# A change to a kernel

A Trainium2 kernel in raw Bass. Each change is traced through the code before it is run; then its result is given, and at the end why.

## The inputs

The reference program's inputs, by name, type and shape:

~~~text
x: float32 [32, 64, 256]
ctx_512: float32 [32, 1601, 64]
L0_xattn_Wq: float32 [256, 256]
L0_xattn_Wkv_expand: float32 [512, 64]
L0_xattn_Wout: float32 [256, 256]
L0_attn_Wq: float32 [256, 2048]
L0_attn_Wk: float32 [256, 512]
L0_attn_Wv: float32 [256, 512]
L0_attn_Wo: float32 [2048, 256]
L0_ffn_norm_w: float32 [256]
L0_ffn_w_gv: float32 [2048, 256]
L0_ffn_w_out: float32 [256, 1024]
~~~

## The kernel

This version passes the check below. Parts that the changes do not touch are left out, as marked.

~~~python
from contextlib import ExitStack
import numpy as np
import concourse.bass as bass
from concourse import mybir
F32 = mybir.dt.float32
F32R = mybir.dt.float32r
BF16 = mybir.dt.bfloat16
ALU = mybir.AluOpType
ACT = mybir.ActivationFunctionType
AX = mybir.AxisListType
ADD_ALL = bass.bass_isa.ReduceOp.add
P = 128
BATCH, SQ, D = 32, 64, 256
L = 64
ROWS = BATCH * SQ
TILES = ROWS // P
CT = 4
CHUNKS = TILES // CT
CR = CT * P
CB = CR // SQ
KD = D // P
XH, XD = 16, 16
OCT = 8
XV = XD + 1
AH, AG, AD = 16, 4, 128
PAIRS = AH // 2
GH = AH // AG
FH = 4 * D
FK = FH // P
HALF = FH // 2
EPS = 1e-5
QB = 127.0
H0_MAX, H1_MAX, STEP, INV, WORTH = 0, 1, 2, 4, 6
ROUND = 1.5 * 2.0 ** 23
PIECE = 512
U = 4
AHEAD = 3
FACTORS = 3
def build(nc, x, ctxT, x_wqT, x_wkT, x_wvT, x_woutT, a_wq, a_wk, a_wv, a_wo, f_norm, f_wgvT, f_woutT,
          c_ident, c_causal, c_cosq, c_cosk, out):
    es = ExitStack()
    with es:
        def sb(name, shape, dt=F32):
            return es.enter_context(nc.sbuf_tensor(name, shape, dt))
        def sem(name):
            return es.enter_context(nc.semaphore(name))
        xres = sb("xres", [P, TILES, D])
# ... lines 48 to 83 left out
        with ExitStack() as p1:
            def sb1(name, shape, dt=F32):
                return p1.enter_context(nc.sbuf_tensor(name, shape, dt))
# ... lines 87 to 97 left out
        with ExitStack() as p2:
            def sb2(name, shape, dt=F32):
                return p2.enter_context(nc.sbuf_tensor(name, shape, dt))
# ... lines 101 to 107 left out
        with ExitStack() as p3:
            def sb3(name, shape, dt=F32):
                return p3.enter_context(nc.sbuf_tensor(name, shape, dt))
# ... lines 111 to 114 left out
        psum = es.enter_context(nc.psum_tensor("psum", [P, 8, 512], F32))
# ... lines 116 to 118 left out
        s_wq = sem("cross_wq_loaded")
# ... lines 120 to 124 left out
        s_out = sem("output_stored")
        s_norm = sem("norm_weights_loaded")
        s_fpiece = sem("mlp_slice_loaded")
        s_lower = sem("lower_halves_zero")
        s_power = sem("scalars_set")
        s_kzero = [sem(f"block_diagonal_k_zero{i}") for i in range(2)]
        s_vone = sem("block_diagonal_v_steps")
        s_set_dve = sem("vector_set_up")
        s_split = sem("attention_weights_split")
        s_psplit = sem("pool_split_steps")
        s_abs = sem("mlp_weights_summed")
        s_tot = sem("mlp_weight_totals")
        s_scale = sem("mlp_weight_scales")
# ... lines 138 to 142 left out
        s_rstd = sem("rstd_ready")
        p1_hn = sem("p1_rows_normalised")
# ... lines 145 to 154 left out
        p1_s = sem("p1_scores_ready")
# ... lines 156 to 213 left out
        p3_y = sem("p3_output_ready")
        qT1 = qT_sb[:, :].rearrange("p (m r) -> p m r", m=KD)
        qT2 = qT_sb[:, :].rearrange("p (e b q) -> p e b q", e=2, b=CB)
        xwq_raw = pT_sb[:, 0, 0:KD * D].rearrange("p (k n) -> p k n", k=KD)
# ... lines 218 to 224 left out
        def bank(i, n=1):
            return psum[:, i:i + n, :].rearrange("p b n -> p (b n)")
        def f32(ap):
            return ap.bitcast(F32)
# ... lines 229 to 231 left out
        out_d = out.rearrange("(t p) c -> p t c", p=P)
        def has(c, o):
            return not isinstance(c, int) or 0 <= c * CT + o < TILES
        def attended(c, i, first):
            if i < 2:
                return [] if first else [(c - 1, AG - 1, 2 * (i % 2) + k) for k in range(2)]
            return [(c, i // 2 - 1, 2 * (i % 2) + k) for k in range(2)]
        def projected(c, i, first):
            if i < 4 and first:
                return [], []
            b, g = (c - 1, AG - 2 + i // 2) if i < 4 else (c, i // 2 - 2)
            h = GH * g + 2 * (i % 2)
            return ([(b, h), (b, h + 1)], []) if i == 3 else ([(b, h)], [(b, h + 1)])
        def steps(c):
            peeled = isinstance(c, int)
            return range(-AHEAD - 1 if peeled and c == 0 else 0, CT + 2 if peeled and c == CHUNKS - 1 else CT)
        def rows_bank(c, o):
            return 6 if has(c, o - 1) else 3
        def k_on_p(w):
            return w.rearrange("(k p) n -> p k n", p=P)
        gv_flat = f_wgvT.rearrange("(p k) n -> p (k n)", p=P)
        fo_flat = f_woutT.rearrange("(p k) n -> p (k n)", p=P)
        wq_d, wk_d, wv_d, wo_d, gv_d, fo_d = (k_on_p(w) for w in (a_wq, a_wk, a_wv, a_wo, f_wgvT, f_woutT))
        def cols(dram, sbuf_list, k, n0):
            return dram[:, k, n0:n0 + PIECE], [t[:, k, n0:n0 + PIECE] for t in sbuf_list]
# ... lines 257 to 259 left out
        N_Q_K_V = len(att_pieces)
# ... lines 261 to 266 left out
        N_ATT, N_MLP = len(att_pieces), len(mlp_pieces)
        def transpose(dst, src, idn):
            return nc.tensor.matmul(dst, src, idn, start=True, stop=True, is_transpose=True)
        block = es.enter_context(nc.Block())
        @block.sync
        def _(sp):
            for c in range(CHUNKS):
                sp.dma_start(xres[:, c * CT:(c + 1) * CT, :],
                             x_d[:, c * CT:(c + 1) * CT, :]).then_inc(s_x[c], 16)
            def load_piece(i):
                if i >= 2:
                    sp.wait_ge(s_pieceused, i - 1)
                dst, src = stage[:, i % 2, :], (att_pieces + mlp_pieces)[i][0]
                if len(src.shape) == 3:
                    dst = dst.rearrange("p (k n) -> p k n", k=src.shape[1])
                sp.dma_start(dst, src).then_inc(s_piece[i % 2], 16)
            def spread_k(c, half):
                bs = slice(half * CB // 2, (half + 1) * CB // 2)
                for h in range(OCT):
                    rows = slice(h * XD, (h + 1) * XD)
                    sp.dma_start(kbd[rows, bs, :, h, :], kraw[rows, bs, :, :]).then_inc(p1_kbd[half], 16)
            load_piece(0)
            load_piece(1)
            sp.wait_ge(p1_ke, 1)
            for half in range(2):
                sp.wait_ge(s_kzero[half], 1)
                spread_k(0, half)
            for i in range(2, 5):
                load_piece(i)
            for c in range(1, CHUNKS):
                sp.wait_ge(p1_ke, c + 1)
                sp.wait_ge(p1_s, c * CT - 2)
                spread_k(c, 0)
                load_piece(5 * c)
                load_piece(5 * c + 1)
                sp.wait_ge(p1_s, c * CT)
                spread_k(c, 1)
                for i in range(5 * c + 2, 5 * c + 5):
                    load_piece(i)
            for i in range(N_ATT, N_ATT + N_MLP):
                load_piece(i)
            sp.wait_ge(p1_x, TILES)
            sp.dma_start(norm_w[:, :], f_norm.to_broadcast([P, D])).then_inc(s_norm, 16)
            with sp.Fori(0, CHUNKS) as it:
                sp.wait_ge(p3_y, it * CT + CT)
                sp.dma_start(out_d[:, bass.ds(it * CT, CT), :],
                             xres[:, bass.ds(it * CT, CT), :]).then_inc(s_out, 16)
            sp.wait_ge(s_out, 16 * CHUNKS)
        @block.gpsimd
        def _(pool):
            nc.gpsimd.memset(kbd[:, CB // 2:CB, :, :, :], 0.0).then_inc(s_kzero[1], 1)
            pool.wait_ge(s_power, 1)
            def inv_root(use, c, ready, n_uses=1):
                pool.wait_ge(s_mv, ready)
                sl = slice(c * CT, (c + 1) * CT)
                nc.gpsimd.tensor_tensor(rstd[:, use:use + n_uses, sl], veps[:, use:use + n_uses, sl],
                                        power[:, 0:n_uses * CT].rearrange("p (u t) -> p u t", u=n_uses),
                                        ALU.pow).then_inc(s_rstd, 1)
            def split(i):
                hi, lo = att_pieces[i][1]
                pool.wait_ge(s_piece[i % 2], 16 * (i // 2 + 1))
                nc.gpsimd.tensor_scalar(hi, stage[:, i % 2, :], 1.0, None, ALU.mult).then_inc(s_psplit, 1)
                pool.wait_ge(s_psplit, i + 1)
                nc.gpsimd.tensor_tensor(lo, stage[:, i % 2, :], f32(hi), ALU.subtract).then_inc(s_pieceused, 1)
            inv_root(0, 0, 1)
            for c in range(CHUNKS):
                for i in range(5 * c, 5 * c + 5):
                    split(i)
                    if i == 5 * c + 1 and c + 1 < CHUNKS:
                        inv_root(0, c + 1, max(2 * c, 1) + 1)
                    if i == 5 * c + 3 and c > 0:
                        inv_root(1, c - 1, 2 * c + 1 + (c + 1 < CHUNKS))
            pool.wait_ge(s_abs, 2 * CHUNKS)
            nc.gpsimd.partition_all_reduce(wtot[:, :, :].rearrange("p w c -> p (w c)"),
                                           wabs[:, :, :].rearrange("p w c -> p (w c)"),
                                           P, ADD_ALL).then_inc(s_tot, 1)
            inv_root(1, CHUNKS - 1, 2 * CHUNKS)
            pool.wait_ge(s_scale, 1)
            for i, (src, (dst,), which) in enumerate(mlp_pieces):
                n, b = N_ATT + i, (N_ATT + i) % 2
                pool.wait_ge(s_piece[b], 16 * (n // 2 + 1))
                st = stage[:, b, :]
                nc.gpsimd.tensor_scalar(st, st, winv[:, which:which + 1], 1.0,
                                        ALU.mult, ALU.min).then_inc(s_pq, 1)
                pool.wait_ge(s_pq, 2 * i + 1)
                nc.gpsimd.tensor_scalar(st, st, -1.0, ROUND, ALU.max, ALU.add).then_inc(s_pq, 1)
                pool.wait_ge(s_pq, 2 * i + 2)
                nc.gpsimd.tensor_scalar(dst, st, -ROUND, None, ALU.add).then_inc(s_pieceused, 1)
            for c in range(CHUNKS - 1):
                inv_root(2, c, 2 * CHUNKS + c + 1, n_uses=2)
            pool.wait_ge(s_norm, 16)
            for t in range(TILES):
                i = t % 2
                if t == AHEAD + 2:
                    inv_root(2, CHUNKS - 1, 3 * CHUNKS, n_uses=2)
                pool.wait_ge(p3_n, t + 1)
                nc.gpsimd.tensor_tensor(u_sb[:, t % U, :], u_sb[:, t % U, :], norm_w[:, :],
                                        ALU.mult).then_inc(p3_u, 1)
                nc.gpsimd.tensor_scalar(ln_sb[:, i, :], xres[:, t, :], mv[:, t, 0:1], rstd[:, 2, t:t + 1],
                                        ALU.subtract, ALU.mult).then_inc(p3_r, 1)
                pool.wait_ge(p3_r, 2 * t + 1)
                nc.gpsimd.tensor_tensor(xres[:, t, :], xres[:, t, :], ln_sb[:, i, :],
                                        ALU.add).then_inc(p3_r, 1)
        @block.scalar
        def _(act):
            def load_ctx(c):
                act.dma_start(ctx_c[0:L, :], ctxT[:, bass.ds(c * CR, CR)]).then_inc(s_ctx, 16)
            load_ctx(0)
            act.dma_start(xwk[0:L, :], x_wkT).then_inc(s_wk, 16)
            act.dma_start(ident[:, :], c_ident).then_inc(s_ident, 16)
            act.dma_start(xwq_raw, k_on_p(x_wqT)).then_inc(s_wq, 16)
            for dst, src in ((causal, c_causal), (cosq, c_cosq), (cosk, c_cosk)):
                act.dma_start(dst[:, :], src).then_inc(s_const, 16)
            act.dma_start(xwv[0:L, :], x_wvT).then_inc(s_w1, 16)
            act.dma_start(xwout[:, :, :], k_on_p(x_woutT)).then_inc(s_w1, 16)
            nc.scalar.preload_act_table(ACT.Exp)
            def k_front(c, banks=2):
                act.wait_ge(p1_k, c + 1)
                nc.scalar.copy(kraw[:, :, :, :].rearrange("p b m k -> p m b k"),
                               bank(banks, 2).rearrange("p (m b k) -> p m b k", m=KD, b=CB)).then_inc(p1_ke, 1)
            def h_front(c):
                act.wait_ge(p1_hT, c + 1)
                nc.scalar.copy(hT_hi[:, :, :], bank(2, 2)).then_inc(p1_hi, 1)
            def h_front_2(c, banks=0):
                act.wait_ge(p2_hT, c + 1)
                nc.scalar.copy(hT_hi[:, :, :], bank(banks, 2)).then_inc(p2_hi, 1)
            def q_front(c):
                act.wait_ge(p1_q, c + 1)
                nc.scalar.mul(qT_sb[:, :], bank(2, 2), XD ** -0.5).then_inc(p1_qe, 1)
            def evacuate_probs(c, o):
                act.wait_ge(p1_pT, c * CT + o + 1)
                nc.scalar.copy(pT_sb[:, o % 2, :], bank(4, 2)).then_inc(p1_pe, 1)
            def evacuate_oT(c, o):
                act.wait_ge(p1_oT, c * CT + o + 1)
                nc.scalar.copy(xoT[:, :, :], psum[:, 7, D:2 * D]).then_inc(p1_oe, 1)
            def phase_1(c, more):
                for j in range(CT):
                    if has(c, j - 2):
                        evacuate_oT(c, j - 2)
                    if has(c, j - 1):
                        evacuate_probs(c, j - 1)
                    act.wait_ge(p1_sh, c * CT + j + 1)
                    nc.scalar.activation(sc_sb[:, j % 2, :], sc_sb[:, j % 2, :],
                                         ACT.Exp).then_inc(p1_p, 1)
                    if j == 1 and more:
                        for half in range(2):
                            act.wait_ge(p1_kbd[half], (c + 1) * OCT * 16)
                        k_front(c + 1)
                    if j == 2 and more:
                        h_front(c + 1)
                    if j == 1 and not more:
                        h_front_2(0, banks=2)
                    if j == 3 and more:
                        q_front(c + 1)
                    if j == 0 and more:
                        act.wait_ge(p1_v, c + 1)
                        load_ctx(c + 1)
                    if j == 0:
                        if has(c, -1):
                            act.wait_ge(s_abs, c * 2)
                        for w, flat in zip(w_slices, (gv_flat, fo_flat)):
                            n = w.shape[1]
                            act.dma_start(w, flat[:, bass.ds(c * n, n)]).then_inc(s_fpiece, 16)
                    if j == 2:
                        act.wait_ge(s_fpiece, c * 32 + 32)
                        for i, w in enumerate(w_slices):
                            nc.scalar.activation(w, w, ACT.Abs,
                                                 accum_out=wabs[:, i, bass.ds(c, 1)]).then_inc(s_abs, 1)
            k_front(0, banks=0)
            h_front(0)
            q_front(0)
            phase_1(0, True)
            with act.Fori(1, CHUNKS - 1) as it:
                phase_1(it, True)
            phase_1(CHUNKS - 1, False)
            evacuate_oT(CHUNKS - 1, CT - 2)
            evacuate_probs(CHUNKS - 1, CT - 1)
            evacuate_oT(CHUNKS - 1, CT - 1)
            def v_front(c, j):
                act.wait_ge(p2_v, c * CT + j + 1)
                for e in range(2):
                    rows = slice(e * SQ, (e + 1) * SQ)
                    last = nc.scalar.copy(vpad[rows, e, j, :], psum[rows, j % 2, :])
                last.then_inc(p2_ve, 1)
            def evacuate_o(c, g, t):
                act.wait_ge(p2_o, (c * AG + g) * CT + t + 1)
                nc.scalar.copy(oT_hi[:, g % 2, :, t * P:(t + 1) * P].rearrange("p h (b q) -> p h b q", b=2),
                               bank(4 + t % 2).rearrange("p (b h q) -> p h b q", b=2, h=GH)
                               ).then_inc(p2_oh, 1)
            def evacuate_yT(c):
                act.wait_ge(p2_y, c + 1)
                nc.scalar.copy(yT_sb[:, :, :], bank(6, 2)).then_inc(p2_ye, 1)
# ... lines 459 to 550 left out
        def _(dve):
            nc.vector.memset(xwk[L:P, :], 0.0)
            nc.vector.memset(xwv[L:P, :], 0.0)
            nc.vector.memset(ctx_c[L:P, :], 0.0).then_inc(s_lower, 1)
            nc.vector.memset(round_bias[:, :], ROUND)
            nc.vector.memset(unround_bias[:, :], -ROUND)
            nc.vector.memset(power[:, :], -0.5).then_inc(s_power, 1)
            nc.vector.memset(kbd[:, 0:CB // 2, :, :, :], 0.0).then_inc(s_kzero[0], 1)
            def chunk_stats(use, first, n):
                for j in range(CT):
                    nc.vector.bn_stats(bn[:, j, :], xres[:, first + j, :]).then_inc(s_stat, 1)
                dve.wait_ge(s_stat, n * 2 * CT + CT)
                nc.vector.memset(carrier[:, 0:1], 0.0)
                for j in range(CT):
                    nc.vector.bn_aggr(mv_c[:, j, :], bn[:, j, :]).then_inc(s_stat, 1)
                dve.wait_ge(s_stat, (n + 1) * 2 * CT)
                last = nc.vector.tensor_scalar(veps[:, use, bass.ds(first, CT)], mv_c[:, :, 1],
                                               1.0, EPS, ALU.mult, ALU.add)
                if use == 2:
                    nc.vector.tensor_scalar(veps[:, 3, bass.ds(first, CT)], mv_c[:, :, 1],
                                            1.0 + EPS, EPS * EPS, ALU.mult, ALU.add)
                nc.vector.tensor_scalar(mv[:, bass.ds(first, CT), :], mv_c[:, :, :],
                                        1.0, None, ALU.mult).then_inc(s_mv, 1)
            def normalise(use, it, done):
                for j in range(CT):
                    nc.vector.tensor_scalar(hn[:, j, :], xres[:, it * CT + j, :],
                                            mv[:, it * CT + j, 0:1], rstd[:, use, bass.ds(it * CT + j, 1)],
                                            ALU.subtract, ALU.mult).then_inc(done, 1)
            def per_head(ap, n):
                return ap.unsqueeze(2).to_broadcast([P, ap.shape[1], n])
            def low_half(hi_ready, lo_ready, banks, c):
                dve.wait_ge(hi_ready, c + 1)
                nc.vector.tensor_tensor(hT_lo[:, :, :].rearrange("p k r -> p (k r)"), bank(banks, 2),
                                        f32(hT_hi[:, :, :]).rearrange("p k r -> p (k r)"),
                                        ALU.subtract).then_inc(lo_ready, 1)
            def v_front(c):
                dve.wait_ge(p1_v, c + 1)
                for e in range(2):
                    rows = slice(e * SQ, (e + 1) * SQ)
                    last = nc.vector.tensor_copy(
                        vbd[rows, :, :, e, 0:XD],
                        psum[rows, 2:4, :].rearrange("p c (b g v) -> p (c b) g v", b=CB // 2, g=OCT))
                last.then_inc(p1_ve, 1)
            def normalise_o(c, o):
                n, i = c * CT + o, o % 2
                pv = psum[:, 6, 0:XH * XV].rearrange("p (h v) -> p h v", h=XH)
                dve.wait_ge(p1_o, n + 1)
                nc.vector.reciprocal(small[:, 2 + i, :], pv[:, :, XD]).then_inc(p1_rc, 1)
                dve.wait_ge(p1_rc, n + 1)
                nc.vector.tensor_tensor(on_sb[:, i, :].rearrange("p (h v) -> p h v", h=XH),
                                        pv[:, :, 0:XD], per_head(small[:, 2 + i, :], XD),
                                        ALU.mult).then_inc(p1_on, 1)
            def add_cross(c, o):
                n = c * CT + o
                dve.wait_ge(p1_y, n + 1)
                nc.vector.tensor_tensor(xres[:, n, :], xres[:, n, :], psum[:, 7, 0:D],
                                        ALU.add).then_inc(p1_x, 1)
            def new_rows_stats(c, n):
                dve.wait_ge(p1_x, c * CT + CT)
                nc.vector.memset(carrier[:, 1:2], 0.0)
                chunk_stats(1, c * CT, n)
            def per_batch(cos):
                return cos[:, :].unsqueeze(1).to_broadcast([P, CB, SQ])
            def evacuate_k(c, g, banks=0):
                dve.wait_ge(p2_k, c * AG + g + 1)
                nc.vector.tensor_tensor(kT[:, g, :].rearrange("p (b k) -> p b k", b=CB),
                                        bank(banks + g % 2).rearrange("p (b k) -> p b k", b=CB),
                                        per_batch(cosk), ALU.mult).then_inc(p2_ke, 1)
            def evacuate_q(c, h):
                dve.wait_ge(p2_q, c * AH + h + 1)
                nc.vector.tensor_tensor(qT2[:, h % 2, :, :],
                                        bank(h % 2).rearrange("p (b k) -> p b k", b=CB),
                                        per_batch(cosq), ALU.mult).then_inc(p2_qe, 1)
            def phase_1(c, more):
                first = not has(c, -1)
                for j in range(CT):
                    n, i = c * CT + j, j % 2
                    s = sc_sb[:, i, :].rearrange("p (h k) -> p h k", h=XH)
                    ps = bank(0, 2).rearrange("p (h k) -> p h k", h=XH)
                    dve.wait_ge(p1_s, n + 1)
                    nc.vector.tensor_reduce(small[:, i, :], ps, AX.X, ALU.max).then_inc(p1_mx, 1)
                    dve.wait_ge(p1_mx, n + 1)
                    nc.vector.tensor_tensor(s, ps, per_head(small[:, i, :], SQ),
                                            ALU.subtract).then_inc(p1_sh, 1)
                    if j == 0 and more:
                        chunk_stats(0, c * CT + CT, 1 if first else 2 * c)
                    if j == 2 and more:
                        low_half(p1_hi, p1_lo, 2, c + 1)
                    if j == 1 and not more:
                        low_half(p2_hi, p2_lo, 2, 0)
                    if has(c, j - 1):
                        normalise_o(c, j - 1)
                    if j == 0:
                        v_front(c)
                    if has(c, j - 2):
                        add_cross(c, j - 2)
                    if j == 1 and more:
                        dve.wait_ge(s_rstd, 2 if first else 2 * c + 1)
                        normalise(0, c + 1, p1_hn)
                    if j == 0 and not more:
                        dve.wait_ge(s_rstd, CHUNKS)
                        normalise(1, 0, p2_hn)
                    if j >= 2 and not more:
                        evacuate_k(0, 2 * j - 4, banks=2)
                        evacuate_k(0, 2 * j - 3, banks=2)
                    if j == 2 and not first:
                        new_rows_stats(c - 1, 2 * c + 1 if more else 2 * c)
            dve.wait_ge(s_x[0], 16)
            chunk_stats(0, 0, 0)
            dve.wait_ge(s_wq, 16)
            nc.vector.tensor_copy(xwq_hi[:, :, :], xwq_raw).then_inc(s_set_dve, 1)
            dve.wait_ge(s_set_dve, 1)
            nc.vector.tensor_tensor(xwq_lo[:, :, :], xwq_raw, f32(xwq_hi[:, :, :]),
                                    ALU.subtract).then_inc(s_set_dve, 1)
            dve.wait_ge(s_rstd, 1)
            normalise(0, 0, p1_hn)
            dve.wait_ge(s_ident, 16)
            nc.vector.tensor_copy(ident_bf[:, :], ident[:, :])
            dve.wait_ge(s_const, 16 * 3)
            nc.vector.tensor_copy(causal_bf[:, :].rearrange("p (h k) -> p h k", h=OCT),
                                  causal[:, :].unsqueeze(1).to_broadcast([P, OCT, SQ])).then_inc(s_set_dve, 1)
            low_half(p1_hi, p1_lo, 2, 0)
            nc.vector.memset(vbd[:, :, :, :, :], 0.0).then_inc(s_vone, 1)
            dve.wait_ge(s_vone, 1)
            nc.vector.memset(vbd[0:SQ, :, :, 0, XD:XV], 1.0)
            nc.vector.memset(vbd[SQ:P, :, :, 1, XD:XV], 1.0).then_inc(s_vone, 1)
            for c in range(1, CHUNKS):
                dve.wait_ge(s_x[c], 16)
                nc.vector.memset(carrier[:, 4 + c:5 + c], 0.0)
            phase_1(0, True)
            with dve.Fori(1, CHUNKS - 1) as it:
                phase_1(it, True)
            phase_1(CHUNKS - 1, False)
            evacuate_q(0, 0)
            normalise_o(CHUNKS - 1, CT - 1)
            add_cross(CHUNKS - 1, CT - 2)
            evacuate_q(0, 1)
            add_cross(CHUNKS - 1, CT - 1)
            def o_low(c, g, t):
                dve.wait_ge(p2_oh, (c * AG + g) * CT + t + 1)
                def rows(ap):
                    return ap[:, g % 2, :, t * P:(t + 1) * P].rearrange("p h (b q) -> p h b q", b=2)
                nc.vector.tensor_tensor(rows(oT_lo),
                                        bank(4 + t % 2).rearrange("p (b h q) -> p h b q", b=2, h=GH),
                                        f32(rows(oT_hi)), ALU.subtract).then_inc(p2_ol, 1)
            def weight_scales():
                dve.wait_ge(s_tot, 1)
                nc.vector.tensor_reduce(wmean[:, :], wtot[:, :, :], AX.X, ALU.add).then_inc(s_set_dve, 1)
                dve.wait_ge(s_set_dve, 5)
                for i, n in enumerate((2 * FH * D, FH * D)):
                    last = nc.vector.tensor_scalar(wscale[:, i:i + 1], wmean[:, i:i + 1], 1.0 / n, 1e-5,
                                                   ALU.mult, ALU.max)
                last.then_inc(s_set_dve, 1)
                dve.wait_ge(s_set_dve, 6)
                nc.vector.reciprocal(winv[:, :], wscale[:, :]).then_inc(s_scale, 1)
            def update_residual(c, y_banks=6):
                dve.wait_ge(p2_yt, c + 1)
                for j in range(CT):
                    n = c * CT + j
                    nc.vector.tensor_tensor(xres[:, n, :], xres[:, n, :],
                                            psum[:, y_banks + j // 2, (j % 2) * D:(j % 2 + 1) * D],
                                            ALU.add).then_inc(p2_x, 1)
                dve.wait_ge(p2_x, c * CT + CT)
                nc.vector.memset(carrier[:, 2:3], 0.0)
                chunk_stats(2, c * CT, c + 2 * CHUNKS)
            def phase_3(c, part):
                def centre_rows(o):
                    t = c * CT + o
                    dve.wait_ge(s_rstd, c + o // CT + 2 * CHUNKS + 1)
                    if has(c, o - U):
                        dve.wait_ge(p3_t, t - U + 1)
                    nc.vector.tensor_scalar(u_sb[:, o % U, :], xres[:, t, :], mv[:, t, 0:1],
                                            rstd[:, 3, bass.ds(t, 1)], ALU.subtract,
                                            ALU.mult).then_inc(p3_n, 1)
                def rows_max(o):
                    t = c * CT + o
                    dve.wait_ge(p3_u, t + 1)
                    nc.vector.tensor_reduce(rowf[:, (o - AHEAD) % U, STEP:STEP + 1], u_sb[:, o % U, :],
                                            AX.X, ALU.max, apply_absolute_value=True).then_inc(p3_um, 1)
# ... lines 730 to 783 left out
            def phase_2(c, first, more):
                s = s2_sb.rearrange("p (b k) -> p b k", b=CB)
                ps = bank(3).rearrange("p (b k) -> p b k", b=CB)
                for i in range(PAIRS):
                    n = c * PAIRS + i
                    filled = first and i < 4
                    if filled:
                        evacuate_q(c, 2 * i + 2)
                    dve.wait_ge(p2_s, n + 1)
                    nc.vector.tensor_reduce(small[:, 4, 0:CB], ps, AX.X, ALU.max).then_inc(p2_mx, 1)
                    dve.wait_ge(p2_mx, n + 1)
                    nc.vector.tensor_tensor(s, ps, per_head(small[:, 4, 0:CB], SQ),
                                            ALU.subtract).then_inc(p2_sh, 1)
                    if i < PAIRS - 1 and not filled:
                        evacuate_q(c, 2 * i + 2)
                    elif i == PAIRS - 1 and more:
                        evacuate_k(c + 1, 0)
                    dve.wait_ge(p2_e, n + 1)
                    nc.vector.tensor_reduce(small[:, 5, 0:CB], s, AX.X, ALU.add).then_inc(p2_rs, 1)
                    dve.wait_ge(p2_rs, 2 * n + 1)
                    nc.vector.reciprocal(small[:, 6, 0:CB], small[:, 5, 0:CB]).then_inc(p2_rs, 1)
                    dve.wait_ge(p2_rs, 2 * n + 2)
                    nc.vector.tensor_tensor(s, s, per_head(small[:, 6, 0:CB], SQ),
                                            ALU.mult).then_inc(p2_p, 1)
                    weighted = attended(c, i, first)
                    for b, g, t in weighted[:1]:
                        o_low(b, g, t)
                    if i < PAIRS - 1:
                        evacuate_q(c, 2 * i + 3)
                    elif more:
                        evacuate_k(c + 1, 1)
                    for b, g, t in weighted[1:]:
                        o_low(b, g, t)
                    if i == 3 and not first:
                        update_residual(c - 1)
                    if first and i == 0:
                        new_rows_stats(CHUNKS - 1, 2 * CHUNKS - 1)
                    if first and i == 1:
                        nc.vector.memset(vpad[SQ:P, 0, :, :], 0.0)
                        nc.vector.memset(vpad[0:SQ, 1, :, :], 0.0).then_inc(s_set_dve, 1)
                    if first and i == 3:
                        weight_scales()
                    if more and i == PAIRS - 3:
                        if first:
                            dve.wait_ge(s_rstd, 2 * CHUNKS)
                        normalise(1, c + 1, p2_hn)
                    if not more and i >= PAIRS - AHEAD - 1:
# ... lines 831 to 851 left out
        def _(pe):
            def three_passes(dst, w_hi, w_lo, m_hi, m_lo, k, nk=KD):
                nc.tensor.matmul(dst, w_hi, m_hi, start=k == 0, stop=False)
                nc.tensor.matmul(dst, w_lo, m_hi, start=False, stop=False)
                return nc.tensor.matmul(dst, w_hi, m_lo, start=False, stop=k == nk - 1)
# ... lines 857 to 863 left out
            def k_front(c, banks=2):
                pe.wait_ge(s_ctx, c * 16 + 16)
                for m in range(KD):
                    last = nc.tensor.matmul(bank(banks + m), xwk[:, m * P:(m + 1) * P], ctx_c[:, :],
                                            start=True, stop=True)
                last.then_inc(p1_k, 1)
            def v_front(c):
                w_par = xwv[:, :].rearrange("p (g e v) -> p e g v", e=2, v=XD)
                for b in range(CB):
                    for e in range(2):
                        last = nc.tensor.matmul(
                            psum[e * SQ:(e + 1) * SQ, 2 + b // 4, (b % 4) * P:(b % 4 + 1) * P],
                            ctx_c[:, b * SQ:(b + 1) * SQ], w_par[:, e, :, :], start=True, stop=True,
                            skip_group_check=True)
                last.then_inc(p1_v, 1)
# ... lines 879 to 886 left out
            def transpose_probs(c, o):
                n = c * CT + o
                pe.wait_ge(p1_p, n + 1)
                if has(c, o - 1):
                    pe.wait_ge(p1_pe, n)
                for g in range(OCT):
                    last = transpose(psum[:, 4 + g // 4, (g % 4) * P:(g % 4 + 1) * P],
                                     sc_sb[:, o % 2, g * P:(g + 1) * P], ident[:, :])
                last.then_inc(p1_pT, 1)
            def attend(c, o):
                n = c * CT + o
                pe.wait_ge(p1_pe, n + 1)
                if o == 0:
                    pe.wait_ge(p1_ve, c + 1)
                if has(c, o - 1):
                    pe.wait_ge(p1_on, n)
                for g in range(OCT):
                    for e in range(2):
                        last = nc.tensor.matmul(
                            psum[e * SQ:(e + 1) * SQ, 6, g * 2 * XV:(g + 1) * 2 * XV],
                            pT_sb[:, o % 2, g * P + e * SQ:g * P + (e + 1) * SQ],
                            vbd[:, 2 * (o % CT) + e, g, :, :].rearrange("p e v -> p (e v)"),
                            start=True, stop=True, skip_group_check=True)
                last.then_inc(p1_o, 1)
            def transpose_o(c, o):
                n = c * CT + o
                pe.wait_ge(p1_on, n + 1)
                if has(c, o - 1):
                    pe.wait_ge(p1_x, n)
                for k in range(KD):
                    last = transpose(psum[:, 7, D + k * P:D + (k + 1) * P],
                                     on_sb[:, o % 2, k * P:(k + 1) * P], ident[:, :])
                last.then_inc(p1_oT, 1)
            def project(c, o):
                pe.wait_ge(p1_oe, c * CT + o + 1)
                for k in range(KD):
                    last = nc.tensor.matmul(psum[:, 7, 0:D], xoT[:, k, :], xwout[:, k, :],
                                            start=k == 0, stop=k == KD - 1)
                last.then_inc(p1_y, 1)
            def k_front_2(c, g, banks=0):
                if g >= 2:
                    pe.wait_ge(p2_ke, c * AG + g - 1)
                else:
                    pe.wait_ge(p2_lo, c + 1)
                gs = slice(g * AD, (g + 1) * AD)
                for k in range(KD):
                    last = three_passes(bank(banks + g % 2), wkv_hi[:, 0, k, gs], wkv_lo[:, 0, k, gs],
                                        hT_hi[:, k, :], hT_lo[:, k, :], k)
                last.then_inc(p2_k, 1)
            def v_front_2(c, j):
                pe.wait_ge(p2_qe, c * AH + j + 3)
                rs = slice(j * P, (j + 1) * P)
                for k in range(KD):
                    last = three_passes(bank(j % 2), hT_hi[:, k, rs], hT_lo[:, k, rs],
                                        wkv_hi[:, 1, k, :], wkv_lo[:, 1, k, :], k)
                last.then_inc(p2_v, 1)
            def project_q(c, h):
                if h < 2:
                    pe.wait_ge(p2_ke, c * AG + h + 3)
                elif 4 <= h < 8:
                    pe.wait_ge(p2_ve, c * CT + h - 3)
                else:
                    pe.wait_ge(p2_qe, c * AH + h - 1)
                hs = slice(h * AD, (h + 1) * AD)
                for k in range(KD):
                    last = three_passes(bank(h % 2), wq_hi[:, k, hs], wq_lo[:, k, hs],
                                        hT_hi[:, k, :], hT_lo[:, k, :], k)
                last.then_inc(p2_q, 1)
            def phase_1(c, more):
                for j in range(CT):
                    n = c * CT + j
                    if j == 0:
                        pe.wait_ge(p1_qe, c + 1)
                    if j % 2 == 0:
                        pe.wait_ge(p1_kbd[j // 2], (c + 1) * OCT * 16)
                    if has(c, j - 1):
                        pe.wait_ge(p1_sh, n)
                    for m in range(KD):
                        nc.tensor.matmul(bank(m), ident_bf[:, :], causal_bf[:, :], start=True, stop=False,
                                         skip_group_check=True)
                        for e in range(2):
                            b = 2 * j + e
                            last = nc.tensor.matmul(
                                psum[e * SQ:(e + 1) * SQ, m, :], qT1[:, m, b * SQ:(b + 1) * SQ],
                                kbd[:, b, m, :, :].rearrange("p h k -> p (h k)"), start=False, stop=True,
                                skip_group_check=True)
                    last.then_inc(p1_s, 1)
                    if has(c, j - 2):
                        transpose_o(c, j - 2)
                    if has(c, j - 1):
                        transpose_probs(c, j - 1)
                    if j == 0:
                        v_front(c)
                    if j == 1 and more:
                        pe.wait_ge(p1_ve, c + 1)
                        k_front(c + 1)
                    if j == 2 and more:
                        pe.wait_ge(p1_ke, c + 2)
                        transpose_rows(c + 1, 2, p1_hn, p1_hT)
                    if j == 3 and more:
                        q_front(c + 1)
                    if j == 1 and not more:
                        pe.wait_ge(p1_ve, c + 1)
                        transpose_rows(0, 2, p2_hn, p2_hT)
                    if j >= 2 and not more:
                        if j == 2:
                            pe.wait_ge(s_pieceused, N_Q_K_V)
                        k_front_2(0, 2 * j - 4, banks=2)
                        k_front_2(0, 2 * j - 3, banks=2)
                    if has(c, j - 1):
                        attend(c, j - 1)
                    if has(c, j - 2):
                        project(c, j - 2)
# ... lines 1000 to 1003 left out
            transpose_rows(0, 2, p1_hn, p1_hT)
            pe.wait_ge(s_set_dve, 2)
            q_front(0)
            pe.wait_ge(s_set_dve, 3)
            pe.wait_ge(s_w1, 16 * 2)
            pe.wait_ge(s_vone, 2)
            phase_1(0, True)
            with pe.Fori(1, CHUNKS - 1) as it:
                phase_1(it, True)
            phase_1(CHUNKS - 1, False)
            transpose_o(CHUNKS - 1, CT - 2)
            transpose_probs(CHUNKS - 1, CT - 1)
            pe.wait_ge(p1_sh, TILES)
            project_q(0, 0)
            attend(CHUNKS - 1, CT - 1)
            project(CHUNKS - 1, CT - 2)
            transpose_o(CHUNKS - 1, CT - 1)
            project_q(0, 1)
            project(CHUNKS - 1, CT - 1)
            def attend(c, g, t):
                pe.wait_ge(p2_pe, c * PAIRS + 2 * g + 2)
                if g == 0 and t == 0:
                    pe.wait_ge(p2_ve, c * CT + CT)
                if t >= 2 or g >= 1:
                    pe.wait_ge(p2_ol, (c * AG + g) * CT + t - 1)
                for e in range(2):
                    last = nc.tensor.matmul(psum[:, 4 + t % 2, e * 2 * P:(e + 1) * 2 * P],
                                            vpad[:, e, t, g * AD:(g + 1) * AD], pT2[:, g % 2, t, :],
                                            start=True, stop=True, skip_group_check=True)
                last.then_inc(p2_o, 1)
# ... lines 1034 to 1042 left out
            def transpose_y(c, y_banks=6):
                pe.wait_ge(p2_ye, c + 1)
                for j in range(CT):
                    for m in range(KD):
                        last = transpose(psum[:, y_banks + j // 2, (j % 2) * D + m * P:(j % 2) * D + (m + 1) * P],
                                         yT_sb[:, m, j * P:(j + 1) * P], ident[:, :])
                last.then_inc(p2_yt, 1)
            def phase_3(c, part):
# ... lines 1051 to 1083 left out
                def down(o):
                    t = c * CT + o
                    pe.wait_ge(p3_he, t + 1)
                    if has(c, o - 1):
                        pe.wait_ge(p3_y, t)
                    for k in range(FK):
                        last = nc.tensor.matmul(psum[:, 7, 0:D], hidT[:, o % 2, k * P:(k + 1) * P],
# ... lines 1091 to 1102 left out
                        gate_value(j + 1, 1)
            def phase_2(c, first, more):
                for i in range(PAIRS):
                    n = c * PAIRS + i
                    early, late = projected(c, i, first)
                    if first and i == 2:
                        pe.wait_ge(s_set_dve, 4)
                    if first and i == 4:
                        pe.wait_ge(s_pieceused, N_ATT)
                    pe.wait_ge(p2_qe, c * AH + 2 * i + 2)
                    if not (first and i == 0):
                        pe.wait_ge(p2_pe, n)
                    for b in range(CB):
                        last = nc.tensor.matmul(
                            psum[(b % 2) * SQ:(b % 2 + 1) * SQ, 2, (b // 2) * P:(b // 2 + 1) * P],
                            kT[:, i // 2, b * SQ:(b + 1) * SQ], qT2[:, :, b, :], start=True, stop=True,
                            skip_group_check=True)
                    last.then_inc(p2_sT, 1)
                    if i == 4 and not first:
                        pe.wait_ge(p2_x, c * CT)
                    for b, h in early:
                        project_o(b, h)
                    fill = not early
                    if fill:
                        project_q(c, 2 * i + 2)
# ... lines 1128 to 1140 left out
                    if i == PAIRS - 1 and more:
                        k_front_2(c + 1, 1)
                    elif i < PAIRS - 1:
                        project_q(c, 2 * i + 3)
                    if i < 2 and first:
                        v_front_2(c, 2 * i)
                    if i == 3 and not first:
                        transpose_y(c - 1)
                    if i == PAIRS - 1 and not more:
                        for b, h in late:
                            project_o(b, h)
                    pe.wait_ge(p2_p, n + 1)
                    for j in range(CT):
                        last = transpose(psum[:, 2, j * P:(j + 1) * P], s2_sb[:, j * P:(j + 1) * P],
                                         ident[:, :])
                    last.then_inc(p2_pT, 1)
                    for b, g, t in weighted[len(before):]:
                        attend(b, g, t)
                    if i < 2:
                        if not first:
                            v_front_2(c, 2 * i)
                        v_front_2(c, 2 * i + 1)
                    if i == PAIRS - 1 and more:
                        k_front_2(c + 1, 2)
                        k_front_2(c + 1, 3)
                        project_q(c + 1, 0)
                        project_q(c + 1, 1)
# ... lines 1168 to 1203 left out
def kernel(x, ctx_512, L0_xattn_Wq, L0_xattn_Wkv_expand, L0_xattn_Wout, L0_attn_Wq, L0_attn_Wk, L0_attn_Wv,
# ... lines 1205 to 1226 left out
    args = [nc.dram_tensor(k, v.shape, F32, kind="ExternalInput").ap() for k, v in arrays.items()]
    out = nc.dram_tensor("out", (ROWS, D), F32, kind="ExternalOutput").ap()
# ... lines 1229 to 1232 left out
~~~

## The check

Each version is built for the chip and then run in the instruction-level simulator with its race detector on. The run must end, and the outputs must be finite and agree with the reference within bounds. A version can fail by a data race, a semaphore race, a deadlock, NaN or inf, wrong values, a read of memory that it has not written, or a refusal by the build. The simulator fills memory that was never written with NaN and refuses most reads of bytes that still belong to an earlier tile.

## Change 1, to the kernel above

~~~diff
--- before.py
+++ after.py
@@ -128,6 +128,7 @@
         s_lower = sem("lower_halves_zero")
         s_power = sem("scalars_set")
         s_kzero = [sem(f"block_diagonal_k_zero{i}") for i in range(2)]
+        s_vzero = sem("padded_v_zero")
         s_vone = sem("block_diagonal_v_steps")
         s_set_dve = sem("vector_set_up")
         s_split = sem("attention_weights_split")
@@ -270,9 +271,11 @@
         block = es.enter_context(nc.Block())
         @block.sync
         def _(sp):
-            for c in range(CHUNKS):
+            def load_x(c):
                 sp.dma_start(xres[:, c * CT:(c + 1) * CT, :],
                              x_d[:, c * CT:(c + 1) * CT, :]).then_inc(s_x[c], 16)
+            load_x(0)
+            sp.dma_start(xwq_raw, k_on_p(x_wqT)).then_inc(s_wq, 16)
             def load_piece(i):
                 if i >= 2:
                     sp.wait_ge(s_pieceused, i - 1)
@@ -287,6 +290,8 @@
                     sp.dma_start(kbd[rows, bs, :, h, :], kraw[rows, bs, :, :]).then_inc(p1_kbd[half], 16)
             load_piece(0)
             load_piece(1)
+            for c in range(1, CHUNKS):
+                load_x(c)
             sp.wait_ge(p1_ke, 1)
             for half in range(2):
                 sp.wait_ge(s_kzero[half], 1)
@@ -307,14 +312,13 @@
                 load_piece(i)
             sp.wait_ge(p1_x, TILES)
             sp.dma_start(norm_w[:, :], f_norm.to_broadcast([P, D])).then_inc(s_norm, 16)
-            with sp.Fori(0, CHUNKS) as it:
-                sp.wait_ge(p3_y, it * CT + CT)
-                sp.dma_start(out_d[:, bass.ds(it * CT, CT), :],
-                             xres[:, bass.ds(it * CT, CT), :]).then_inc(s_out, 16)
-            sp.wait_ge(s_out, 16 * CHUNKS)
+            with sp.Fori(0, TILES) as it:
+                sp.wait_ge(p3_y, it + 1)
+                sp.dma_start(out_d[:, bass.ds(it, 1), :], xres[:, bass.ds(it, 1), :]).then_inc(s_out, 16)
+            sp.wait_ge(s_out, 16 * TILES)
         @block.gpsimd
         def _(pool):
-            nc.gpsimd.memset(kbd[:, CB // 2:CB, :, :, :], 0.0).then_inc(s_kzero[1], 1)
+            nc.gpsimd.memset(kbd[:, 0:CB // 2, :, :, :], 0.0).then_inc(s_kzero[0], 1)
             pool.wait_ge(s_power, 1)
             def inv_root(use, c, ready, n_uses=1):
                 pool.wait_ge(s_mv, ready)
@@ -340,6 +344,9 @@
             nc.gpsimd.partition_all_reduce(wtot[:, :, :].rearrange("p w c -> p (w c)"),
                                            wabs[:, :, :].rearrange("p w c -> p (w c)"),
                                            P, ADD_ALL).then_inc(s_tot, 1)
+            pool.wait_ge(p1_s, TILES)
+            nc.gpsimd.memset(vpad[SQ:P, 0, :, :], 0.0).then_inc(s_vzero, 1)
+            nc.gpsimd.memset(vpad[0:SQ, 1, :, :], 0.0).then_inc(s_vzero, 1)
             inv_root(1, CHUNKS - 1, 2 * CHUNKS)
             pool.wait_ge(s_scale, 1)
             for i, (src, (dst,), which) in enumerate(mlp_pieces):
@@ -374,7 +381,6 @@
             load_ctx(0)
             act.dma_start(xwk[0:L, :], x_wkT).then_inc(s_wk, 16)
             act.dma_start(ident[:, :], c_ident).then_inc(s_ident, 16)
-            act.dma_start(xwq_raw, k_on_p(x_wqT)).then_inc(s_wq, 16)
             for dst, src in ((causal, c_causal), (cosq, c_cosq), (cosk, c_cosk)):
                 act.dma_start(dst[:, :], src).then_inc(s_const, 16)
             act.dma_start(xwv[0:L, :], x_wvT).then_inc(s_w1, 16)
@@ -439,8 +445,8 @@
             with act.Fori(1, CHUNKS - 1) as it:
                 phase_1(it, True)
             phase_1(CHUNKS - 1, False)
+            evacuate_probs(CHUNKS - 1, CT - 1)
             evacuate_oT(CHUNKS - 1, CT - 2)
-            evacuate_probs(CHUNKS - 1, CT - 1)
             evacuate_oT(CHUNKS - 1, CT - 1)
             def v_front(c, j):
                 act.wait_ge(p2_v, c * CT + j + 1)
@@ -555,7 +561,10 @@
             nc.vector.memset(round_bias[:, :], ROUND)
             nc.vector.memset(unround_bias[:, :], -ROUND)
             nc.vector.memset(power[:, :], -0.5).then_inc(s_power, 1)
-            nc.vector.memset(kbd[:, 0:CB // 2, :, :, :], 0.0).then_inc(s_kzero[0], 1)
+            nc.vector.memset(vbd[:, :, :, :, :], 0.0).then_inc(s_vone, 1)
+            dve.wait_ge(s_vone, 1)
+            nc.vector.memset(vbd[0:SQ, :, :, 0, XD:XV], 1.0)
+            nc.vector.memset(vbd[SQ:P, :, :, 1, XD:XV], 1.0).then_inc(s_vone, 1)
             def chunk_stats(use, first, n):
                 for j in range(CT):
                     nc.vector.bn_stats(bn[:, j, :], xres[:, first + j, :]).then_inc(s_stat, 1)
@@ -657,23 +666,20 @@
                         new_rows_stats(c - 1, 2 * c + 1 if more else 2 * c)
             dve.wait_ge(s_x[0], 16)
             chunk_stats(0, 0, 0)
+            dve.wait_ge(s_rstd, 1)
+            normalise(0, 0, p1_hn)
             dve.wait_ge(s_wq, 16)
             nc.vector.tensor_copy(xwq_hi[:, :, :], xwq_raw).then_inc(s_set_dve, 1)
             dve.wait_ge(s_set_dve, 1)
             nc.vector.tensor_tensor(xwq_lo[:, :, :], xwq_raw, f32(xwq_hi[:, :, :]),
                                     ALU.subtract).then_inc(s_set_dve, 1)
-            dve.wait_ge(s_rstd, 1)
-            normalise(0, 0, p1_hn)
             dve.wait_ge(s_ident, 16)
             nc.vector.tensor_copy(ident_bf[:, :], ident[:, :])
             dve.wait_ge(s_const, 16 * 3)
             nc.vector.tensor_copy(causal_bf[:, :].rearrange("p (h k) -> p h k", h=OCT),
                                   causal[:, :].unsqueeze(1).to_broadcast([P, OCT, SQ])).then_inc(s_set_dve, 1)
             low_half(p1_hi, p1_lo, 2, 0)
-            nc.vector.memset(vbd[:, :, :, :, :], 0.0).then_inc(s_vone, 1)
-            dve.wait_ge(s_vone, 1)
-            nc.vector.memset(vbd[0:SQ, :, :, 0, XD:XV], 1.0)
-            nc.vector.memset(vbd[SQ:P, :, :, 1, XD:XV], 1.0).then_inc(s_vone, 1)
+            nc.vector.memset(kbd[:, CB // 2:CB, :, :, :], 0.0).then_inc(s_kzero[1], 1)
             for c in range(1, CHUNKS):
                 dve.wait_ge(s_x[c], 16)
                 nc.vector.memset(carrier[:, 4 + c:5 + c], 0.0)
@@ -685,7 +691,6 @@
             normalise_o(CHUNKS - 1, CT - 1)
             add_cross(CHUNKS - 1, CT - 2)
             evacuate_q(0, 1)
-            add_cross(CHUNKS - 1, CT - 1)
             def o_low(c, g, t):
                 dve.wait_ge(p2_oh, (c * AG + g) * CT + t + 1)
                 def rows(ap):
@@ -696,12 +701,12 @@
             def weight_scales():
                 dve.wait_ge(s_tot, 1)
                 nc.vector.tensor_reduce(wmean[:, :], wtot[:, :, :], AX.X, ALU.add).then_inc(s_set_dve, 1)
-                dve.wait_ge(s_set_dve, 5)
+                dve.wait_ge(s_set_dve, 4)
                 for i, n in enumerate((2 * FH * D, FH * D)):
                     last = nc.vector.tensor_scalar(wscale[:, i:i + 1], wmean[:, i:i + 1], 1.0 / n, 1e-5,
                                                    ALU.mult, ALU.max)
                 last.then_inc(s_set_dve, 1)
-                dve.wait_ge(s_set_dve, 6)
+                dve.wait_ge(s_set_dve, 5)
                 nc.vector.reciprocal(winv[:, :], wscale[:, :]).then_inc(s_scale, 1)
             def update_residual(c, y_banks=6):
                 dve.wait_ge(p2_yt, c + 1)
@@ -787,6 +792,8 @@
                 for i in range(PAIRS):
                     n = c * PAIRS + i
                     filled = first and i < 4
+                    if first and i == 0:
+                        add_cross(CHUNKS - 1, CT - 1)
                     if filled:
                         evacuate_q(c, 2 * i + 2)
                     dve.wait_ge(p2_s, n + 1)
@@ -798,6 +805,8 @@
                         evacuate_q(c, 2 * i + 2)
                     elif i == PAIRS - 1 and more:
                         evacuate_k(c + 1, 0)
+                    if first and i < 2:
+                        evacuate_q(c, 2 * i + 3)
                     dve.wait_ge(p2_e, n + 1)
                     nc.vector.tensor_reduce(small[:, 5, 0:CB], s, AX.X, ALU.add).then_inc(p2_rs, 1)
                     dve.wait_ge(p2_rs, 2 * n + 1)
@@ -808,9 +817,9 @@
                     weighted = attended(c, i, first)
                     for b, g, t in weighted[:1]:
                         o_low(b, g, t)
-                    if i < PAIRS - 1:
+                    if i < PAIRS - 1 and not (first and i < 2):
                         evacuate_q(c, 2 * i + 3)
-                    elif more:
+                    elif i == PAIRS - 1 and more:
                         evacuate_k(c + 1, 1)
                     for b, g, t in weighted[1:]:
                         o_low(b, g, t)
@@ -818,9 +827,6 @@
                         update_residual(c - 1)
                     if first and i == 0:
                         new_rows_stats(CHUNKS - 1, 2 * CHUNKS - 1)
-                    if first and i == 1:
-                        nc.vector.memset(vpad[SQ:P, 0, :, :], 0.0)
-                        nc.vector.memset(vpad[0:SQ, 1, :, :], 0.0).then_inc(s_set_dve, 1)
                     if first and i == 3:
                         weight_scales()
                     if more and i == PAIRS - 3:
@@ -1011,15 +1017,14 @@
             with pe.Fori(1, CHUNKS - 1) as it:
                 phase_1(it, True)
             phase_1(CHUNKS - 1, False)
+            transpose_probs(CHUNKS - 1, CT - 1)
             transpose_o(CHUNKS - 1, CT - 2)
-            transpose_probs(CHUNKS - 1, CT - 1)
             pe.wait_ge(p1_sh, TILES)
             project_q(0, 0)
             attend(CHUNKS - 1, CT - 1)
             project(CHUNKS - 1, CT - 2)
+            project_q(0, 1)
             transpose_o(CHUNKS - 1, CT - 1)
-            project_q(0, 1)
-            project(CHUNKS - 1, CT - 1)
             def attend(c, g, t):
                 pe.wait_ge(p2_pe, c * PAIRS + 2 * g + 2)
                 if g == 0 and t == 0:
@@ -1106,7 +1111,7 @@
                     n = c * PAIRS + i
                     early, late = projected(c, i, first)
                     if first and i == 2:
-                        pe.wait_ge(s_set_dve, 4)
+                        pe.wait_ge(s_vzero, 2)
                     if first and i == 4:
                         pe.wait_ge(s_pieceused, N_ATT)
                     pe.wait_ge(p2_qe, c * AH + 2 * i + 2)
@@ -1118,6 +1123,8 @@
                             kT[:, i // 2, b * SQ:(b + 1) * SQ], qT2[:, :, b, :], start=True, stop=True,
                             skip_group_check=True)
                     last.then_inc(p2_sT, 1)
+                    if first and i == 0:
+                        project(CHUNKS - 1, CT - 1)
                     if i == 4 and not first:
                         pe.wait_ge(p2_x, c * CT)
                     for b, h in early:
@@ -1144,6 +1151,7 @@
                         project_q(c, 2 * i + 3)
                     if i < 2 and first:
                         v_front_2(c, 2 * i)
+                        v_front_2(c, 2 * i + 1)
                     if i == 3 and not first:
                         transpose_y(c - 1)
                     if i == PAIRS - 1 and not more:
@@ -1156,9 +1164,8 @@
                     last.then_inc(p2_pT, 1)
                     for b, g, t in weighted[len(before):]:
                         attend(b, g, t)
-                    if i < 2:
-                        if not first:
-                            v_front_2(c, 2 * i)
+                    if i < 2 and not first:
+                        v_front_2(c, 2 * i)
                         v_front_2(c, 2 * i + 1)
                     if i == PAIRS - 1 and more:
                         k_front_2(c + 1, 2)
~~~

### Trace

1. Hunks in order (TILES = 16, CHUNKS = 4, CT = 4).
- New semaphore `s_vzero`.
- SP: `load_x(0)`, then the `xwq_raw` DMA (`s_wq`, taken from ACT); `load_x(1..3)` follow pieces 0 and 1.
- SP: output stored per tile (`p3_y`, `s_out` up to 256).
- Pool zeroes `kbd` half 0 (`s_kzero[0]`), and after `p1_s >= 16` the two `vpad` pads (`s_vzero`).
- ACT tail: `evacuate_probs(3,3)` before `evacuate_oT(3,2)`.
- DVE set-up: `vbd` memsets first, `normalise(0,0)` before the `xwq` split, `kbd` half 1 zeroed after `low_half` (`s_kzero[1]`).
- DVE: `add_cross(3,3)` (bank 7) moves into `phase_2`, i = 0; `s_set_dve` waits 5, 6 become 4, 5; `evacuate_q(0,3)` and `(0,5)` come earlier; `vpad` memsets removed.
- PE tail reordered (banks 0, 1, 4 to 7); `project(3,3)` moves into `phase_2`; wait on `s_vzero`; `v_front_2(0,1)` and `(0,3)` come before the `p2_p` wait.

2. Start-up. Can the late `s_kzero[1]` close a cycle? The memset follows `low_half`, which waits `p1_hi >= 1` from ACT `h_front(0)`. That needs `transpose_rows(0, ...)` (body left out) and `k_front(0)`, all before any printed `p1_kbd` wait. SP stalls at `s_kzero[1]` with pieces 0, 1 and all `load_x` already issued, so `dve.wait_ge(s_x[c], 16)` can be met. `inv_root(0,0,1)` needs only `s_power` and `s_mv`. Each `kbd` half is zeroed before `spread_k(0, half)` through its own semaphore, now with the engines swapped. No cycle appears.

3. Moved set-up accesses. `xwq_raw` is read after `dve.wait_ge(s_wq, 16)`, and only this DMA increments `s_wq`; it is a plain copy, legal from SP. `normalise(0,0)` reads `mv` and `rstd` after `s_rstd >= 1`, which follows `s_mv >= 1`. The `vbd` ones are written after `s_vone >= 1`; `v_front` later writes columns `0:XD`, disjoint from `XD:XV`, and PE still waits `s_vone >= 2`. All three reads have a writer and a wait.

4. `s_set_dve`. Increments: `xwq_hi` 1, `xwq_lo` 2, `causal_bf` 3. The removed `vpad` memset took one increment with it, and PE's wait for 4 went with it. The reduce in `weight_scales` gives 4, `last.then_inc` gives 5, matching the new waits 4 and 5.

5. End of phase 1, PE order against its waits.
- `transpose_probs(3,3)`: `p1_p >= 16`, `p1_pe >= 15`; both come from ACT's j = 3 trip. Banks 4, 5 are free by `p1_pe`.
- `transpose_o(3,2)`: `p1_on >= 15`, `p1_x >= 14`, both from DVE's j = 3 trip.
- ACT waits `p1_pT >= 16`, then `p1_oT >= 15`, the order in which PE now produces them.
- `attend(3,3)`: `p1_pe >= 16`. `project(3,2)`: `p1_oe >= 15`, so ACT has left bank 7, and `p1_x >= 14` put `add_cross(3,1)` behind it.
- `project_q(0,1)`: `p2_ke >= 4`, bank 1, after `pe.wait_ge(p1_sh, TILES)`.
- `transpose_o(3,3)`: `p1_on >= 16`, `p1_x >= 15`; DVE runs `normalise_o(3,3)` and `add_cross(3,2)` without needing it.

`evacuate_oT(3,3)` overwrites `xoT`, which `project(3,2)` read. It waits `p1_oT >= 16`, and the Trainium skill, "TensorE: Matmul & The Clock Gate", states that matmuls end in program order. Each wait is reachable.

6. The deferred `project(3,3)`. PE waits `p2_qe >= 2` (from `evacuate_q(0,1)`, still before `phase_2`), writes scores to bank 2, then `project` waits `p1_oe >= 16` and raises `p1_y` to 16. DVE's `add_cross(3,3)` waits `p1_y >= 16`, ahead of `evacuate_q(0,2)`; PE needs `p2_qe >= 3` only at `v_front_2(0,0)`, after `project`. Only `attend` is visibly redefined, so `project` is the phase 1 function. `new_rows_stats(3, 7)` waits `p1_x >= 16`, met earlier in the same trip. The later use of banks 6, 7 by `project_o` is left out; it follows `p2_qe` waits that DVE raises after `add_cross`.

7. Banks 0 and 1, first chunk of phase 2.
- i = 0: `project_q(0,2)` bank 0 waits `p2_qe >= 1`; `project_q(0,3)` bank 1 waits 2; `v_front_2(0,0)` bank 0 waits 3; `v_front_2(0,1)` bank 1 waits 4, now before `p2_p >= 1`.
- Does 4 arrive before `p2_p`? The new `if first and i < 2: evacuate_q(c, 2 * i + 3)` stands after the subtract and before `p2_e`; it waits `p2_q >= 4`, which `project_q(0,3)` gives just before. So the count arrives without PE passing `p2_p`.
- i = 1: `project_q(0,4)` waits `p2_ve >= 1`, `(0,5)` waits 2, `v_front_2(0,2)` waits `p2_qe >= 5`, `(0,3)` waits 6, given by the early `evacuate_q(0,5)`.
- i = 2: `project_q(0,6)`, `(0,7)` wait `p2_ve >= 3`, 4.
- The rewritten branch skips heads 3 and 5 at the old place, and `elif i == PAIRS - 1 and more` keeps `evacuate_k(c + 1, 1)` from firing at i = 0, 1. For i = 7 and for chunks 1 to 3 both versions issue the same calls.
- `evacuate_q(0,3)` overwrites `qT2[:, 1]`, read by the scores of i = 0, which precede `project_q(0,3)` on PE.

ACT's `phase_2` and PE lines 1128 to 1140 are left out. On the printed lines each bank alternates writer and reader by semaphore.

8. `vpad` on Pool. The operand is SBUF, partitions 64 to 127 and 0 to 63. The pads `[SQ:P, 0]` and `[0:SQ, 1]` are disjoint from ACT's `vpad[rows, e, j, :]`. Both memsets increment, and the wait is for the full 2, at i = 2; `attended` returns nothing for i < 2 when `first`, so the first `attend` comes after it. Can Pool stall? `p1_s = 16` needs PE past `s_pieceused >= N_Q_K_V`, and all splits precede the new wait in Pool's order. `inv_root(1,3,8)` follows directly. The `p1` and `p2` tensors come from successive scopes, and their declarations are left out. `p1_s >= 16` ends the reads of `kbd`, and `s_abs >= 8` those of `w_slices`; `sc_sb`, `pT_sb`, `vbd`, `on_sb` and `xoT` are still live then. Which bytes `vpad` covers cannot be formed from the printed lines, and the same holds for phase 2 buffers against `xoT` and `xwout` in step 6.

9. Output. Trip 0 waits `p3_y >= 1` and stores tile 0; trip 7 waits 8; trip 15 waits 16. `down` waits `p3_y >= t` per tile, so the count runs per tile; its increment, in `finish`, is left out. Shapes are `[128, 1, 256]` on both sides. The Trainium skill, "DMA: Bandwidth & Descriptors", warns that partial counts on a shared DMA semaphore prove nothing; the only wait is the total, 16 · 16 = 256, below the 512 that `p1_kbd` reaches.

10. Weighing. No printed line yields a cycle, a miscount or an unordered bank access. The riskiest new access is Pool's early memset of `vpad`, closed on the reader side by `pe.wait_ge(s_vzero, 2)` and against `kbd` by `pool.wait_ge(p1_s, TILES)`; an overlap with another live phase 1 tensor would be a data race, but no printed line shows one. The version is expected to pass.

Verdict before the run: it passes the check (chance of passing: 66 in 100).

### Result

The version failed with a data race.

~~~text
RaceCondition: Serialization hazard (Pool instruction with Q7 core 4 writing SBUF partitions 64-79 then Pool instruction with Q7 core 0 writing SBUF partitions 64-79): the earlier instruction is Pool instruction #55 and engine Pool is only synchronized with Pool instructions through #52 when the current instruction issues; two Q7 cores both reading, or both writing, the same 16 SBUF partitions at the same time can corrupt data and hang the Pool engine (seen on trn2 hardware). Make the Pool engine wait for the earlier instruction's completion before it issues the current one.
Earlier instruction:
I-318 :  PL PartitionAllReduce wait:S[mlp_weights_summed]>=8 out=[dt.float32@wtot_set:[[8, 128], [1, 8]]] in=[dt.float32@wabs_set:[[8, 128], [1, 8]]] isa_opcode=240 verify=True op_name=PartitionAllReduce _channels=128 _reduce_op=ReduceOp.add  update:S[mlp_weight_totals]++1
Current instruction:
I-320 :  PL Memset wait:S[p1_scores_ready]>=16 out=[dt.float32@vpad_set+262144:[[4096, 64], [1, 2048]]] mode=Const constant=0  update:S[padded_v_zero]++1
~~~

## Trying a fix

The message sets `PartitionAllReduce` (I-318, Pool #55, core 4 writing partitions 64-79 of `wtot`) against the first new memset (I-320). A Pool instruction counts its Q7 cores from the operand's start partition; `vpad[SQ:P, 0, :, :]` starts at 64 (offset 262144 = 64 · 4096), so core 0 writes 64-79. `pool.wait_ge(p1_s, TILES)` counts PE work and never waits for the reduce, so Pool is synchronized only through #52. The added `vpad[SQ:P, ...]` memset set this off. The same slip follows it: `inv_root(1, CHUNKS - 1, 2 * CHUNKS)` spans all partitions, its core 4 on 64-79, and waits only on `s_mv`. Pool must wait for `s_tot` before the memsets and for both `s_vzero` increments before `inv_root`. The two memsets need no wait between them: cores 0-3 serve 64-127, then 0-63. Waits here keep the memsets on Pool and early.

~~~diff
--- before.py
+++ after.py
@@ -346,6 +346,8 @@
                                            P, ADD_ALL).then_inc(s_tot, 1)
             pool.wait_ge(p1_s, TILES)
+            pool.wait_ge(s_tot, 1)
             nc.gpsimd.memset(vpad[SQ:P, 0, :, :], 0.0).then_inc(s_vzero, 1)
             nc.gpsimd.memset(vpad[0:SQ, 1, :, :], 0.0).then_inc(s_vzero, 1)
+            pool.wait_ge(s_vzero, 2)
             inv_root(1, CHUNKS - 1, 2 * CHUNKS)
             pool.wait_ge(s_scale, 1)
~~~

`s_tot >= 1` puts the reduce, and the full-width Pool work before it, ahead of the shifted memset; `s_vzero >= 2` ends both memsets before `inv_root`. Both counts are raised by Pool instructions already issued, so neither wait can close a cycle, and no count changes. What remains is a fault hidden behind this one: `vpad` or another phase 2 tensor may share bytes with a live phase 1 tensor, which no printed line settles. Passing is more likely than not. Chance of passing: 77 in 100.

The patched version passed the check.

The run confirms that the two waits together clear the reported race; it does not test the `s_vzero` wait alone, nor was the patched version run on a chip. The patch cures the fault. Pool gives up overlap between the reduce, the memsets and `inv_root(1, CHUNKS - 1, 2 * CHUNKS)`; the change keeps everything else. No other printed Pool operand starts above partition 0.

## Why change 1 failed

The deciding rule comes from the message: two Q7 cores must not write the same 16 partitions at once. `wtot` and `vpad` are different tensors, but the rule goes by partitions, so disjoint bytes do not help. The Trainium skill, "GPSIMD Engine Reference", states that consecutive Pool instructions are no barrier between cores. Before the change these memsets ran on DVE. On trn2 such a meeting has been seen to corrupt data and hang the engine, as the message says; whether it happens depends on timing.

The trace in hindsight. Step 8 visited the memsets and noted "partitions 64 to 127 and 0 to 63", then tested only byte overlap, the readers and stalls. It never named the preceding Pool instruction, `partition_all_reduce`, and passed over the next with "`inv_root(1,3,8)` follows directly".

The diff showed both signs: the new lines stand right after `.then_inc(s_tot, 1)` with no Pool wait on `s_tot`, and `vpad[SQ:P, 0, :, :]` is the only printed Pool operand that starts above partition 0.

Step 10 picked the right access as riskiest, but neither of the two lines it gave as closing it makes Pool wait for the reduce. Its remaining worry, overlap with live phase 1 tensors, was not the fault: the patched version keeps the same `p1_s` wait and passes the check. The semaphore counts in steps 4, 5, 7 and 9 recount correctly on the printed lines.

To carry over. When a change adds a Pool instruction, count its Q7 cores from the start partition of each operand and compare them with those of the Pool instructions before and after it. Where different cores would both read, or both write, the same 16 partitions, or one core would read what another wrote, the earlier instruction's completion must be ordered before the later one issues. Where the two instructions are memsets or elementwise ones and share no bytes, equal start partitions give the same cores and disjoint partitions cannot meet, so neither needs such a wait (the patched version has none between its two memsets, whose partitions are disjoint). This applies even when the tensors differ, and a wait for another engine's work does not by itself supply that order.
